# Placing the first value-tile projection in the prologue and re-laying the prologue's PSUM bank ring

A Trainium2 kernel in raw Bass, reviewed for correctness before it was run.

## The reference

~~~python
import numpy as np
import jax
import jax.numpy as jnp
def _softmax(x, axis=-1):
    return jax.nn.softmax(x, axis=axis)
def _gelu(x):
    return jax.nn.gelu(x, approximate=True)
def _silu(x):
    return jax.nn.silu(x)
def _sigmoid(x):
    return jax.nn.sigmoid(x)
def _layernorm(x, axis=-1, eps=1e-05):
    m = jnp.mean(x, axis=axis, keepdims=True)
    v = jnp.var(x, axis=axis, keepdims=True)
    return (x - m) / jnp.sqrt(v + eps)
def _scatter_add(tgt, idx, src, axis=0):
    return tgt.at[idx].add(src)
def _segment_sum(src, seg, n):
    return jax.ops.segment_sum(src, seg, n)
kernel_name = 'mk_decoder_preln_d1_seqx_r8_1f55f2'
def setup_inputs(seed: int=0):
    np.random.seed(seed)
    _w = jnp.asarray
    def _rec_inputs():
        import jax
        import jax.numpy as jnp
        _rk = jax.random.key(seed)
        x = 7.22e-05 + 1 * jax.random.normal(jax.random.fold_in(_rk, 1), (4, 256, 256), jnp.float32)
        _lenS = 256 - jax.random.randint(jax.random.fold_in(_rk, 7), (4,), 0, max(1, 256 // 4) + 1, jnp.int32)
        _lenS2 = 1601 - jax.random.randint(jax.random.fold_in(_rk, 8), (4,), 0, max(1, 1601 // 4) + 1, jnp.int32)
        _ctx_512P = jax.random.normal(jax.random.fold_in(_rk, 11), (4, 16, 64), jnp.float32)
        _ctx_512c = jax.random.dirichlet(jax.random.fold_in(_rk, 511), 0.3 * jnp.ones((16,), jnp.float32), (4, 1601))
        _ctx_512t = jnp.einsum('bsk,bkd->bsd', _ctx_512c, _ctx_512P)
        _ctx_512t = _ctx_512t * jax.lax.rsqrt(jnp.mean(jnp.square(_ctx_512t)) + 1e-12) * 0.953939
        ctx_512 = -0.000514642 + 1.00011 * (_ctx_512t + 0.3 * jax.random.normal(jax.random.fold_in(_rk, 611), (4, 1601, 64), jnp.float32))
        return (x, ctx_512)
    x, ctx_512 = _rec_inputs()
    def _L0_attn_setup():
        import jax, jax.numpy as jnp
        import numpy as np
        H = 32
        KV = 8
        D = 64
        WIN = 64
        BASE = 10000.0
        def _rope_tables(S):
            inv_freq = 1.0 / BASE ** (jnp.arange(0, D, 2, dtype=jnp.float32) / D)
            t = jnp.arange(S, dtype=jnp.float32)
            freqs = t[:, None] * inv_freq[None, :]
            emb = jnp.concatenate([freqs, freqs], axis=-1)
            return (jnp.cos(emb)[:, None, :], jnp.sin(emb)[:, None, :])
        def _rotate_half(u):
            return jnp.concatenate([-u[..., D // 2:], u[..., :D // 2]], axis=-1)
        key = jax.random.key(seed)
        ks = jax.random.split(key, 5)
        B, S, DIM = (2, 256, 256)
        x = jax.random.normal(ks[0], (B, S, DIM), dtype=jnp.float32)
        wq = jax.random.normal(ks[1], (H * D, DIM), dtype=jnp.float32) * 0.02
        wk = jax.random.normal(ks[2], (KV * D, DIM), dtype=jnp.float32) * 0.02
        wv = jax.random.normal(ks[3], (KV * D, DIM), dtype=jnp.float32) * 0.02
        wo = jax.random.normal(ks[4], (DIM, H * D), dtype=jnp.float32) * 0.02
        return {'x': x, 'wq': wq, 'wk': wk, 'wv': wv, 'wo': wo}
    _L0_attn_all = _L0_attn_setup()
    _L0_attn_in = {k: v for k, v in _L0_attn_all.items() if k in ('wq', 'wk', 'wv', 'wo')}
    del _L0_attn_all
    def _L0_xattn_setup():
        import jax, jax.numpy as jnp
        import numpy as np
        B, S, H, NH, L = (2, 256, 256, 16, 64)
        HD = H // NH
        key = jax.random.key(seed)
        k1, k2, k3, k4, k5 = jax.random.split(key, 5)
        scale = 0.02
        return {'q': jax.random.normal(k1, (B, S, H), dtype=jnp.float32), 'latent_kv': jax.random.normal(k2, (B, S, L), dtype=jnp.float32), 'Wq': jax.random.normal(k3, (H, H), dtype=jnp.float32) * scale, 'Wkv_expand': jax.random.normal(k4, (2 * H, L), dtype=jnp.float32) * scale, 'Wout': jax.random.normal(k5, (H, H), dtype=jnp.float32) * scale}
    _L0_xattn_all = _L0_xattn_setup()
    _L0_xattn_in = {k: v for k, v in _L0_xattn_all.items() if k in ('Wq', 'Wkv_expand', 'Wout')}
    del _L0_xattn_all
    def _L0_ffn_setup():
        import jax, jax.numpy as jnp
        import numpy as np
        def _sparsify_2to4(h):
            B, S, I = h.shape
            g = h.reshape(B, S, I // 4, 4)
            a = jnp.abs(g)
            _, idx = jax.lax.top_k(a, 2)
            pos = jnp.arange(4)
            mask = (pos == idx[..., 0:1]) | (pos == idx[..., 1:2])
            return (g * mask.astype(g.dtype)).reshape(B, S, I)
        key = jax.random.key(seed)
        k1, k2, k3, k4 = jax.random.split(key, 4)
        B, S, H, I = (4, 256, 256, 1024)
        x = jax.random.normal(k1, (B, S, H), dtype=jnp.float32)
        w_gate = jax.random.normal(k2, (H, I), dtype=jnp.float32) / np.sqrt(H)
        w_up = jax.random.normal(k3, (H, I), dtype=jnp.float32) / np.sqrt(H)
        w_down = jax.random.normal(k4, (I, H), dtype=jnp.float32) / np.sqrt(I)
        return {'x': x, 'w_gate': w_gate, 'w_up': w_up, 'w_down': w_down}
    _L0_ffn_all = _L0_ffn_setup()
    _L0_ffn_in = {k: v for k, v in _L0_ffn_all.items() if k in ('w_gate', 'w_up', 'w_down')}
    del _L0_ffn_all
    return {'x': x, 'ctx_512': ctx_512, 'L0_attn_wq': _L0_attn_in['wq'], 'L0_attn_wk': _L0_attn_in['wk'], 'L0_attn_wv': _L0_attn_in['wv'], 'L0_attn_wo': _L0_attn_in['wo'], 'L0_xattn_Wq': _L0_xattn_in['Wq'], 'L0_xattn_Wkv_expand': _L0_xattn_in['Wkv_expand'], 'L0_xattn_Wout': _L0_xattn_in['Wout'], 'L0_ffn_w_gate': _L0_ffn_in['w_gate'], 'L0_ffn_w_up': _L0_ffn_in['w_up'], 'L0_ffn_w_down': _L0_ffn_in['w_down']}
def reference(x, ctx_512, L0_attn_wq, L0_attn_wk, L0_attn_wv, L0_attn_wo, L0_xattn_Wq, L0_xattn_Wkv_expand, L0_xattn_Wout, L0_ffn_w_gate, L0_ffn_w_up, L0_ffn_w_down):
    import jax
    import jax.numpy as jnp
    def _L0_attn_ref(x, wq, wk, wv, wo):
        import jax, jax.numpy as jnp
        import numpy as np
        H = 32
        KV = 8
        D = 64
        WIN = 64
        BASE = 10000.0
        def _rope_tables(S):
            inv_freq = 1.0 / BASE ** (jnp.arange(0, D, 2, dtype=jnp.float32) / D)
            t = jnp.arange(S, dtype=jnp.float32)
            freqs = t[:, None] * inv_freq[None, :]
            emb = jnp.concatenate([freqs, freqs], axis=-1)
            return (jnp.cos(emb)[:, None, :], jnp.sin(emb)[:, None, :])
        def _rotate_half(u):
            return jnp.concatenate([-u[..., D // 2:], u[..., :D // 2]], axis=-1)
        B, S, _ = x.shape
        q = (x @ wq.T).reshape(B, S, H, D)
        k = (x @ wk.T).reshape(B, S, KV, D)
        v = (x @ wv.T).reshape(B, S, KV, D)
        cos, sin = _rope_tables(S)
        q = q * cos + _rotate_half(q) * sin
        k = k * cos + _rotate_half(k) * sin
        q = q.transpose(0, 2, 1, 3)
        k = jnp.repeat(k.transpose(0, 2, 1, 3), H // KV, axis=1)
        v = jnp.repeat(v.transpose(0, 2, 1, 3), H // KV, axis=1)
        scale = 1.0 / jnp.sqrt(jnp.float32(D))
        scores = jnp.einsum('bhqd,bhkd->bhqk', q, k) * scale
        i = jnp.arange(S)[:, None]
        j = jnp.arange(S)[None, :]
        window_mask = jnp.abs(i - j) > WIN // 2
        causal_mask = j > i
        masked = window_mask | causal_mask
        scores = jnp.where(masked[None, None], -jnp.inf, scores)
        attn = jax.nn.softmax(scores, axis=-1)
        out = jnp.einsum('bhqk,bhkd->bhqd', attn, v)
        out = out.transpose(0, 2, 1, 3).reshape(B, S, H * D)
        return out @ wo.T
    def _L0_xattn_ref(q, latent_kv, Wq, Wkv_expand, Wout):
        import jax, jax.numpy as jnp
        import numpy as np
        B, S, H, NH, L = (2, 256, 256, 16, 64)
        HD = H // NH
        b, sq, _ = q.shape
        sk = latent_kv.shape[1]
        qp = q @ Wq.T
        kv = latent_kv @ Wkv_expand.T
        k, v = jnp.split(kv, 2, axis=-1)
        qh = qp.reshape(b, sq, NH, HD).transpose(0, 2, 1, 3)
        kh = k.reshape(b, sk, NH, HD).transpose(0, 2, 1, 3)
        vh = v.reshape(b, sk, NH, HD).transpose(0, 2, 1, 3)
        inv_sqrt_d = 1.0 / jnp.sqrt(jnp.float32(HD))
        scores = jnp.einsum('bhqd,bhkd->bhqk', qh, kh) * inv_sqrt_d
        causal = jnp.tril(jnp.ones((sq, sk), dtype=bool))
        scores = jnp.where(causal, scores, jnp.finfo(scores.dtype).min)
        attn = jax.nn.softmax(scores, axis=-1)
        out = jnp.einsum('bhqk,bhkd->bhqd', attn, vh)
        out = out.transpose(0, 2, 1, 3).reshape(b, sq, H)
        return out @ Wout.T
    def _L0_ffn_ref(x, w_gate, w_up, w_down):
        import jax, jax.numpy as jnp
        import numpy as np
        def _sparsify_2to4(h):
            B, S, I = h.shape
            g = h.reshape(B, S, I // 4, 4)
            a = jnp.abs(g)
            _, idx = jax.lax.top_k(a, 2)
            pos = jnp.arange(4)
            mask = (pos == idx[..., 0:1]) | (pos == idx[..., 1:2])
            return (g * mask.astype(g.dtype)).reshape(B, S, I)
        h = jax.nn.silu(jnp.einsum('bsh,hi->bsi', x, w_gate)) * jnp.einsum('bsh,hi->bsi', x, w_up)
        h_sparse = _sparsify_2to4(h)
        return jnp.einsum('bsi,ih->bsh', h_sparse, w_down)
    x = x + _L0_attn_ref(_layernorm(x, axis=-1), L0_attn_wq, L0_attn_wk, L0_attn_wv, L0_attn_wo)
    x = x + _L0_xattn_ref(_layernorm(x, axis=-1), ctx_512, L0_xattn_Wq, L0_xattn_Wkv_expand, L0_xattn_Wout)
    x = x + _L0_ffn_ref(_layernorm(x, axis=-1), L0_ffn_w_gate, L0_ffn_w_up, L0_ffn_w_down)
    return x
_drawn_inputs = setup_inputs
def setup_inputs(seed=0):
    import zlib
    import numpy as np
    out = dict(_drawn_inputs(seed))
    spreads = {}
    factors = {'L0_attn_wq': 4.545, 'L0_attn_wk': 4.394, 'L0_xattn_Wq': 41.962}
    for name, (base, spread) in spreads.items():
        noise = np.random.default_rng([zlib.crc32(name.encode()), seed]).standard_normal(out[name].shape)
        drawn = base * np.exp(spread * noise) if base else spread * noise
        out[name] = jnp.asarray(drawn.astype(out[name].dtype))
    for name, factor in factors.items():
        out[name] = (out[name] * factor).astype(out[name].dtype)
    return out
~~~

## The kernel before

This version passed the check below.

Parts that the change does not touch are left out, as marked.

~~~python
from contextlib import ExitStack
import numpy as np
import concourse.bass as bass
from concourse import mybir
ALU = mybir.AluOpType
ACT = mybir.ActivationFunctionType
AX = mybir.AxisListType
F32 = mybir.dt.float32
F32R = mybir.dt.float32r
BF16 = mybir.dt.bfloat16
P = 128
B, S, D = 4, 256, 256
KT = D // P
TT = S // P
H, KV, HD = 32, 8, 64
R = H // KV
HALF = HD // 2
WIN = 32
QB = 32
NQB = S // QB
WK = QB + WIN
PAIRS = KV // 2
GROUPS = KV // 4
QG = GROUPS * R
RG = QG + GROUPS
XH, XD, L = 16, 16, 64
HG = XH * XD // P
HPT = P // XD
XU0, XU1 = 4, 8
XU = XU0 + XU1
WCHUNKS = 8
LATE = 4
WARM = 10
SWAPPED = (2, 3, 4, 5, 6)
V0_AFTER = 3
ROUNDED = 4
UNITS = NQB + XU
SPLIT = (3, 4, 5, 6, 7, 8, 9)
SPLIT_ORDER = [g for g in SPLIT if g >= QG] + [g for g in SPLIT if g < QG]
EARLY_SPLIT = 2
FF = 1024
FC = FF // (4 * P)
EPS = 1e-5
MASKED = -1.0e37
LAG_T, LAG_V = 3, 4
V_BLOCKS = 16 * 2 * 2 * (P // QB)
V_SECOND = V_BLOCKS - 2 * 16
ND = 4
NPT = 4
HEAD = 3
LATE_AT = (2, 4)
LAST_FILL = (13, 15)
X_FILL = {1: 0, 3: 1, 5: 2, 7: 3, 9: 4, 12: 5}
OUT0_AT = 10
IDLE_UNITS = {13: 1, 14: 1}
IDLE = {"scores": 2, "values": 1, "transposes": 1, "gates": 1, "ranks": 3, "last": 1}
HELD_AT = 2
BANK_S, BANK_PT, BANK_O, BANKS_M = 0, 2, 4, (6, 7, 5)
NM = 3
NF = 3
NEXT_USES = [("ln1", 0), ("k0", 1), ("k1", 2), ("q0", 0), ("q1", 1), ("q2", 2), ("q3", 0), ("v0", 1), ("q4", 2), ("q5", 0),
             ("q6", 1), ("q7", 2), ("v1", 0), ("xv", 1), ("xk", 2)]
USES = [("wo0", 0), ("ln1", 1), ("v0", 1), ("wo1", 0), ("ln20", 2), ("xq0", 1), ("v1", 2), ("k0", 1), ("ln21", 0),
        ("k1", 2), ("xq1", 0), ("q0", 1), ("late", 0), ("q1", 2), ("q2", 1), ("q3", 0), ("q4", 2), ("out0", 1), ("q5", 0),
        ("out1", 1), ("q6", 2), ("q7", 0), ("xv", 2), ("ln3", 1), ("xk", 2), ("down", 1)]
FFN_USES = [f"{w}{c}{j}" for c in range(FC) for j in range(2) for w in ("gate", "up")]
ORDER = [(u, None, k) for u, k in NEXT_USES]
ORDER += [(u, b, k) for b in range(B) for u, k in USES
          if (b + 1 < B or u not in dict(NEXT_USES)) and (b or u != "v1")]
ORDER = [("v1", 0, k) if u == "late" and b == 0 else (u, b, k) for u, b, k in ORDER]
HELD = B - 2
LAST_USES = [("up10", 1), ("wo0", 0), ("wo1", 0), ("ln20", 2), ("xq0", 1), ("late", 1), ("ln21", 0), ("xq1", 0), ("spread0", 0),
             ("spread1", 2), ("out0", 2), ("out1", 2), ("ln3", 0), ("down", 1)]
ORDER = [o for o in ORDER if o[1] != B - 1 and o[:2] != ("down", HELD)]
ORDER += [(u, HELD if u == "up10" else B - 1, k) for u, k in LAST_USES]
PLACE = {(u, b): (k, sum(o[2] == k for o in ORDER[:n])) for n, (u, b, k) in enumerate(ORDER)}
FFN_ORDER = [(u, b) for b in range(B) for u in FFN_USES if not (b == HELD and u.endswith(("10", "11")))]
n = FFN_ORDER.index((FFN_USES[0], B - 1))
FFN_BANKS = [(o, i % NF) for i, o in enumerate(FFN_ORDER[:n])]
FFN_BANKS += [(("gate10", HELD), 0), (("gate11", HELD), 1), (("up11", HELD), 2)]
FFN_BANKS += [(o, i % NF) for i, o in enumerate(FFN_ORDER[n:])]
FFN_PLACE = {o: (NM + k, sum(l == k for _, l in FFN_BANKS[:i])) for i, (o, k) in enumerate(FFN_BANKS)}
def ring_use(name, b):
    return PLACE[name, b] if (name, b) in PLACE else FFN_PLACE[name, b]
def cross_heads(j):
    if j < XU0:
        return [HPT * (j // 2) + j % 2 + 2 * k for k in range(4)]
    j -= XU0
    return [HPT * (j // 4) + 4 * (j % 2) + j // 2 % 2 + 2 * k for k in range(2)]
def build(nc, x, ctxT, wqk, wv, wo, xwq, xwk, xwv, xwo, wgu, wd, trig, masks, ident, rowmask, out):
    es = ExitStack()
    with es:
        def sb(name, shape, dt=F32):
            return es.enter_context(nc.sbuf_tensor(name, shape, dt))
        def sem(name):
            return es.enter_context(nc.semaphore(name))
        with nc.sbuf_tensor("wqk_sb", [P, KT, RG - len(SPLIT), 2, P], F32) as wqk_sb:
            pass
        spread = sb("spread", [P, HPT // 2, P + 2], F32R)
        sb("wqk_others", [P, wqk_sb.shape[1] * wqk_sb.shape[2] * 2 * P - HPT // 2 * (P + 2)])
        wv_sb = sb("wv_sb", [P, KT, KV * HD])
        with nc.sbuf_tensor("wq_raw", [P, KT, len(SPLIT), 2, P], F32) as wq_raw:
            pass
        wq_lo = sb("wq_lo", [P, KT, len(SPLIT), 2, P], F32R)
        wq_hi = sb("wq_hi", [P, KT, len(SPLIT), 2, P], F32R)
        wo_sb = sb("wo_sb", [P, PAIRS, R, D])
        xwq_sb = sb("xwq_sb", [P, KT, D])
        xwkv_sb = sb("xwkv_sb", [2 * L, D])
        xwv_sb, xwk_sb = xwkv_sb[0:L, :], xwkv_sb[L:2 * L, :]
        xwo_sb = sb("xwo_sb", [P, HG, D])
        wgu_hi = sb("wgu_hi", [P, KT, 2, FC * 4, P], F32R)
        wgu_lo = sb("wgu_lo", [P, KT, 2, FC * 4, P], F32R)
        wd_sb = sb("wd_sb", [P, FC * 4, D])
        trig_sb = sb("trig_sb", [P, 2, S])
        mask_sb = sb("mask_sb", [P, 2 * WK + P], BF16)
        ident_sb = sb("ident_sb", [P, P])
        ident_bf = sb("ident_bf", [P, P], BF16)
        minus_bf = sb("minus_bf", [P, P], BF16)
        rowmask_sb = sb("rowmask_sb", [P, HPT + 2])
        wcols = KT * 2 * FC * 4 * P // WCHUNKS
        x_buf = sb("x_buf", [P, 3, TT, D])
        rows = [x_buf[:, b % 3] for b in range(B)]
        stats = sb("stats", [P, 3, TT, 6])
        moments = sb("moments", [P, 3, TT, 2])
        vareps = sb("vareps", [P, 3, TT])
        power = sb("power", [P, 1])
        spare = sb("spare", [P, 1])
        rstd = sb("rstd", [P, 3, TT])
        xn = sb("xn", [P, TT, D])
        xnT = sb("xnT", [P, 2, KT, S])
        x3_hi = sb("x3_hi", [P, KT, S], F32R)
        x3_lo = sb("x3_lo", [P, KT, S], F32R)
        rope = sb("rope", [P, 2, 2, 2, S])
        qs = sb("qs", [P, PAIRS, NQB, R, QB])
        window_o = [qs[:, :, t * NQB // TT:(t + 1) * NQB // TT].rearrange("p c u r s -> p c (u r s)")
                    .rearrange("p c (r n) -> p c r n", r=R) for t in range(TT)]
        kd = sb("kd", [P, PAIRS, 2, WIN + S])
        v_sb = sb("v_sb", [P, TT, 2, PAIRS, HD])
        vb = sb("vb", [P, P // QB, TT, PAIRS, HD])
        prob = sb("prob", [P, ND, 512])
        mask_f = prob[:, 0, 0:2 * WK + P]
        warm = prob[:, 1, 0:P]
        mx = sb("mx", [P, ND, 8])
        total = sb("total", [P, ND, 8])
        inv = sb("inv", [P, ND, 8])
        pT = sb("pT", [P, NPT, 512])
        ctx_sb = sb("ctx_sb", [2 * L, S])
        k2p = [sb("k2_hi", [P, HG, S], F32R), sb("k2_lo", [P, HG, S], F32R)]
        q2p = [[t[:].rearrange("p k s -> p (k s)").rearrange("p (t g n) -> p t g n", t=TT, g=HG)
                for t in ((x3_hi, x3_lo) if b + 1 < B else k2p)] for b in range(B)]
        xs_hi, xs_lo = k2p
        v2z = sb("v2z", [P, TT, XH, 2 * XD])
        o2T = sb("o2T", [P, HG, S])
        with nc.sbuf_tensor("work", [P, 16, S], F32) as work:
            pass
        q4 = sb("q4", [P, 2 * TT, HPT // 2, HG, P], F32R)
        k4 = sb("k4", [P, HPT // 2, 2, HG, S], F32R)
        raw = work[:].rearrange("p (c k) s -> p c (k s)", c=WCHUNKS)
        of_rope = [rope[:, k].rearrange("p a c s -> p (a c) s") for k in range(2)]
        hidden = [[work[:, 8:12, :], of_rope[0]] if b == HELD else [work[:, 0:4, :], work[:, 8:12, :]] for b in range(B)]
        mags = [[work[:, 12:16, :], of_rope[1] if b == HELD else work[:, 12:16, :]] for b in range(B)]
        beats = work[:, 4:7, :].bitcast(BF16).rearrange("p a (b s) -> p (a b) s", b=2)
        part_first = xn[:].rearrange("p t d -> p (t d)").bitcast(BF16).rearrange("p (k s) -> p k s", k=4)
        part_late = work[:, 0:2, :].bitcast(BF16).rearrange("p a (b s) -> p (a b) s", b=2)
        held_bf = pT[:].rearrange("p c n -> p (c n)").bitcast(BF16).rearrange("p (k s) -> p k s", s=S)
        held_beats, held_part, held_wins = held_bf[:, 0:6, :], held_bf[:, 6:10, :], held_bf[:, 10:14, :]
        wins = o2T[:].rearrange("p g s -> p (g s)").bitcast(BF16).rearrange("p (k s) -> p k s", k=4)
        ps = es.enter_context(nc.psum_tensor("ps", [P, 8, 512], F32))
        swaps = {g: ps[:, n, :] for n, g in enumerate(SWAPPED)}
        s_ident = sem("s_ident")
        s_trig = sem("s_trig")
        s_masks = sem("s_masks")
        s_rows = sem("s_rows")
        s_warm = sem("s_warm")
        s_swap = sem("s_swap")
        s_wk = sem("s_wk")
        s_wq = [sem(f"s_wq{k}") for k in range(QG // 2)]
        s_wv = sem("s_wv")
        s_whalf = sem("s_whalf")
        s_wsplit = sem("s_wsplit")
        s_xhi = sem("s_xhi")
        s_xlo = sem("s_xlo")
        s_wrest = [sem(f"s_w{n}") for n in ("wo", "xattn", "d")]
        s_wo, s_xw, s_wd = s_wrest
        s_xkv = sem("s_xkv")
        s_xln = sem("s_xln")
        s_xfirst = sem("s_xfirst")
        s_ctx = sem("s_ctx")
        s_zero = sem("s_zero")
        s_cbf = sem("s_cbf")
        s_filled = [sem(f"s_filled{k}") for k in range(NM + NF)]
        s_drained = [sem(f"s_drained{k}") for k in range(NM + NF)]
        s_stats = sem("s_stats")
        s_mom = sem("s_mom")
        s_power = sem("s_power")
        s_var = sem("s_var")
        s_rstd = sem("s_rstd")
        s_xn = sem("s_xn")
        s_sums = sem("s_sums")
        s_kd = sem("s_kd")
        s_vfirst = sem("s_vfirst")
        s_vb = sem("s_vb")
        s_x3hi = sem("s_x3hi")
        s_wraw = [sem(f"s_wraw{k}") for k in range(WCHUNKS // 2)]
        s_whi = sem("s_whi")
        s_wlo = sem("s_wlo")
        s_score = sem("s_score")
        s_max = sem("s_max")
        s_sub = sem("s_sub")
        s_exp = sem("s_exp")
        s_sum = sem("s_sum")
        s_inv = sem("s_inv")
        s_norm = sem("s_norm")
        s_tr = sem("s_tr")
        s_pT = sem("s_pT")
        s_pTv = sem("s_pTv")
        s_av = sem("s_av")
        s_oT = sem("s_oT")
        s_k2hi = sem("s_k2hi")
        s_kx = sem("s_kx")
        s_k4 = sem("s_k4")
        s_q2hi = sem("s_q2hi")
        s_qx = sem("s_qx")
        s_q4 = [sem(f"s_q4{t}") for t in range(TT)]
        s_o2T = sem("s_o2T")
        s_mag = sem("s_mag")
        s_beats = sem("s_beats")
        s_part = sem("s_part")
        s_wins = sem("s_wins")
        s_minus = sem("s_minus")
        s_spread = sem("s_spread")
        s_ranks = sem("s_ranks")
        s_kept = sem("s_kept")
        s_out = sem("s_out")
        kx = nc.dram_tensor("kx", (2, P, HG * S), F32, kind="Internal").ap()
        qx = nc.dram_tensor("qx", (2, TT, P, HG * P), F32, kind="Internal").ap()
        def bank(name, b):
            k, _ = ring_use(name, b)
            return ps[:, BANKS_M[k] if k < NM else BANK_PT + k - NM, :]
        rank_banks = [ps[:, BANKS_M[k], :].rearrange("p (t n) -> p t n", t=2) for k in (0, 2)]
        def half_banks(name, b):
            return bank(name, b).rearrange("p (t n) -> p t n", t=2)
        def quarter_banks(name, b):
            return bank(name, b).rearrange("p (t n) -> p t n", t=4)
        def wait_filled(eng, name, b):
            k, n = ring_use(name, b)
            eng.wait_ge(s_filled[k], n + 1)
        def wait_drained(eng, name, b):
            k, n = ring_use(name, b)
            eng.wait_ge(s_drained[k], n + 1)
        def wait_pT(eng, u):
            k = u - UNITS * (B - 1) - NQB
            if 0 <= k < XU0:
                eng.wait_ge(s_pTv, k + 1)
            else:
                eng.wait_ge(s_pT, u + 1 - (XU0 if k >= XU0 else 0))
        def weights(g, n=1):
            if g in SPLIT:
                return wq_raw[:, :, SPLIT.index(g):SPLIT.index(g) + n]
            at = g - sum(h < g for h in SPLIT)
            return wqk_sb[:, :, at:at + n]
        def before(b):
# ... lines 263 to 277 left out
        def _(sp):
# ... lines 279 to 293 left out
            def cross_keys(n):
                wait_drained(sp, "xk", n - 2 if n > 1 else None)
                for part in range(2):
                    sp.dma_start(kx[part], k2p[part][:].bitcast(F32).rearrange("p g s -> p (g s)")).then_inc(s_kx, 16)
# ... lines 298 to 302 left out
            def cross_queries(b, t):
# ... lines 304 to 312 left out
                for c in range(4):
                    sp.dma_start(q4[c::4, t].bitcast(F32).rearrange("p i g n -> p i (g n)"),
                                 qx[c % 2, t].rearrange("(i m) n -> m i n", m=2 * XD)).then_inc(s_q4[t], 16)
            def latents(b):
# ... lines 317 to 350 left out
            sp.dma_start(rows[1], load_x(1)).then_inc(s_xln, 16)
            wait_filled(sp, "xk", None)
            latents(1)
            cross_keys(1)
            for b in range(B):
# ... lines 356 to 368 left out
                if b + 2 < B:
                    wait_filled(sp, "xk", b)
                    latents(b + 2)
                if b + 1 < B:
# ... lines 373 to 377 left out
        def _(pe):
# ... lines 379 to 426 left out
            def unit_scores(b, i):
# ... lines 428 to 447 left out
                else:
# ... lines 449 to 463 left out
                    for k, pair in enumerate(pairs):
                        mm = pe.matmul(o[:, 2 * k * keys:2 * (k + 1) * keys], q4[:, tile, pair, g, :],
                                       k4[:, pair, :, g, 0:keys], start=False, stop=(2 * k + 2 == n),
                                       skip_group_check=True)
# ... lines 468 to 484 left out
            def unit_values(b, i):
# ... lines 486 to 490 left out
                if i == 0:
                    if b == 0:
                        pe.wait_ge(s_vfirst, V_BLOCKS)
                    wait_drained(pe, "xk", before(b))
                    if b:
                        pe.wait_ge(s_o2T, TT * b)
# ... lines 497 to 505 left out
            def cross_values(b, units):
# ... lines 507 to 510 left out
                if j == 0:
                    if b == B - 1:
                        wait_drained(pe, "up11", HELD)
                    wait_drained(pe, "xv", before(b))
                    pe.wait_ge(s_oT, NQB * (b + 1))
                if j == XU0:
# ... lines 517 to 541 left out
            def latent_values(b, n=None):
                if n:
                    pe.wait_ge(s_ctx, 32 * n)
                claim("xv", b)
                for t in range(TT):
                    mm = pe.matmul(half_banks("xv", b)[:, t, :], ctx_sb[0:L, t * P:(t + 1) * P], xwv_sb,
                                   start=True, stop=True)
                mm.then_inc(filled("xv", b), 1)
            def latent_keys(b, n=None):
                if n:
                    pe.wait_ge(s_ctx, 32 * n)
                claim("xk", b)
                for g in range(HG):
                    mm = pe.matmul(half_banks("xk", b)[:, g, :], xwk_sb[:, g * P:(g + 1) * P], ctx_sb[L:2 * L, :],
                                   start=True, stop=True)
                mm.then_inc(filled("xk", b), 1)
            def cross_norm(b, t, n):
                claim(f"ln2{t}", b)
# ... lines 560 to 643 left out
            def batch(b, more):
                for i in range(HEAD, NQB + LAG_V):
# ... lines 646 to 649 left out
                    if i == NQB + LAG_V - 1 and more:
                        transpose_norm("ln1", b, 3 * b + 2)
                    if i >= NQB and more:
                        window_out(b, 0, pair=i - NQB)
# ... lines 654 to 660 left out
                if more:
                    wait_drained(pe, "ln1", b)
                    v_tile("v0", b, 0)
                    window_out(b, 1, pair=0)
                else:
# ... lines 666 to 673 left out
                if more:
                    if b:
                        v_tile("v1", b, 1)
                    rope_group("k0", b, QG)
                if not more:
                    down(HELD, 0, (0, 1, 2))
                cross_norm(b, 1, n)
                if more:
                    rope_group("k1", b, QG + 1, halves=(0,))
                else:
                    down(HELD, 0, (3,))
                cross_q(b, 1)
                if more:
                    rope_group("k1", b, QG + 1, halves=(1,))
                for i in range(XU + LAG_V):
                    if i in X_FILL and more:
# ... lines 690 to 700 left out
                    elif i in LATE_AT:
                        v_tile("v1", b, 1, (LATE_AT.index(i),))
                    if i < XU:
                        unit_scores(b, NQB + i)
                    if LAG_T <= i < XU + LAG_T:
                        unit_transpose(b, NQB + i - LAG_T)
                    if i in LAST_FILL and more:
                        rope_group("q6", b, 6, halves=(LAST_FILL.index(i),))
                    k = i - LAG_V
                    if 0 <= k < XU0:
# ... lines 711 to 719 left out
                else:
                    rope_group("q7", b, 7, halves=(0,))
                cross_out(b, 1)
                if more:
                    latent_values(b, b + 2)
                    transpose_norm("ln3", b, 3 * b + 4, (0,))
                    rope_group("q7", b, 7, halves=(1,))
                    transpose_norm("ln3", b, 3 * b + 4, (1,))
                    latent_keys(b)
# ... lines 729 to 760 left out
            pe.wait_ge(s_ident, 16)
            transpose_norm("ln1", None, 1)
            for _ in range(2):
                pe.matmul(ps[:, BANK_O, 0:P], warm, warm, start=True, stop=True)
            wait_drained(pe, "ln1", None)
            pe.wait_ge(s_wk, 16 * GROUPS)
            rope_group("k0", None, QG)
            rope_group("k1", None, QG + 1)
            for g in range(QG):
                pe.wait_ge(s_wq[g // 2], 16 if (g in SPLIT) == (g ^ 1 in SPLIT) else 32)
                rope_group(f"q{g}", None, g)
                if g == V0_AFTER:
                    pe.wait_ge(s_wv, 16)
                    v_tile("v0", None, 0)
            v_tile("v1", None, 1)
            pe.wait_ge(s_cbf, 2)
            pe.wait_ge(s_zero, 2)
# ... lines 778 to 786 left out
        def _(dve):
# ... lines 788 to 922 left out
            def keys_rest(b):
                n = 1 if b is None else b + 2
                dve.wait_ge(s_k2hi, n)
                if n > 1:
                    dve.wait_ge(s_kx, 32 * (n - 1))
                dve.tensor_tensor(k2p[1][:], half_banks("xk", b), k2p[0][:].bitcast(F32), ALU.subtract)\
                   .then_inc(drained("xk", b), 1)
            def next_group(name, b, k):
                rope_group(name, b, RG * (b + 1) + k)
# ... lines 932 to 938 left out
            def batch(b, more):
# ... lines 940 to 944 left out
                if more:
# ... lines 946 to 950 left out
                    for t in range(TT):
                        normalise(rows[b + 1], 0, 3 * b + 2, t, ("ln3", b - 1) if b else ("ln1", None))
                if b:
                    sparsify(b - 1, 1 if more else 0)
                n = 3 * b + (3 if more else 2)
                prior = ("ln1", b) if more else ("ln3", b - 1)
                row_moments(rows[b], 1, n, 0, "wo", b)
                normalise(rows[b], 1, n, 0, prior)
# ... lines 959 to 970 left out
                if more:
                    next_group("k0", b, 1)
                else:
                    dve.wait_ge(s_wins, FC * HELD + 2)
                    keep([held_wins[:, j, :] for j in range(4)], HELD, 1)
                queries_rest(b, 1)
                if more:
                    next_group("k1", b, 2)
                for i in range(XU + LAG_V):
                    if i < XU:
                        unit_max(b, NQB + i)
                    if not more and i == 1:
                        for half in range(2):
                            wait_filled(dve, f"spread{half}", b)
                            dve.tensor_copy(q4[:, 1, 2 * half:2 * half + 2].rearrange("p i g n -> p (i g n)"),
                                            bank(f"spread{half}", b)).then_inc(drained(f"spread{half}", b), 1)
                    if 1 <= i <= XU:
# ... lines 988 to 998 left out
                if more:
                    next_group("q6", b, 9)
                row_moments(rows[b], 2, n + 1, 1, "out", b)
                normalise(rows[b], 2, n + 1, 1)
# ... lines 1003 to 1005 left out
                if more:
                    next_group("q7", b, 10)
                else:
                    add_out("late", b, HELD)
# ... lines 1010 to 1043 left out
        def _(pool):
# ... lines 1045 to 1078 left out
            def batch(b, more):
# ... lines 1080 to 1085 left out
                else:
                    wait_filled(pool, "q2", HELD)
                    pool.memset(spread[:].bitcast(F32), 0.0).then_inc(s_spread, 1)
                n = 3 * b + (3 if more else 2)
# ... lines 1090 to 1105 left out
                if more:
                    next_group(b, "k0", 1)
                    next_group(b, "k1", 2)
                for i in range(XU + LAG_V):
                    if 1 <= i <= XU:
# ... lines 1111 to 1115 left out
                if more:
                    next_group(b, "q6", 9)
                inverse_root(2, n + 1, (1,))
                if more:
                    next_group(b, "q7", 10)
            pool.memset(power[:], -0.5).then_inc(s_power, 1)
            pool.memset(vb[:, 0, 0], 0.0)
# ... lines 1123 to 1134 left out
        def _(act):
# ... lines 1136 to 1139 left out
            def round_rows(b):
                act.wait_ge(s_kx, 32 * (b + 1))
                wait_drained(act, "ln1", b)
                act.activation(xs_hi[:], xnT[:, 0], ACT.Copy).then_inc(s_xhi, 1)
            def half_weights(n):
# ... lines 1145 to 1205 left out
            def latent_keys(b):
                wait_filled(act, "xk", b)
                if b is not None:
                    act.wait_ge(s_kx, 32 * (b + 1))
                act.activation(k2p[0][:], half_banks("xk", b), ACT.Copy).then_inc(s_k2hi, 1)
            def latent_values(b):
                wait_filled(act, "xv", b)
                src = half_banks("xv", b).rearrange("p t (h e d) -> p t h e d", h=XH // 2, e=2)
                for e in range(2):
                    for t in range(TT):
                        ins = act.activation(v2z[:, t, e::2, e * XD:(e + 1) * XD], src[:, t, :, e, :], ACT.Copy)
                ins.then_inc(drained("xv", b), 1)
            def round_weights(c):
                act.wait_ge(s_wraw[c // 2], 16)
# ... lines 1220 to 1231 left out
            def batch(b, more):
                for i in range(HEAD, NQB + LAG_V):
                    if i == NQB + LAG_V - 1 and more:
                        copy_norm("ln1", b, 0)
                    if LAG_T <= i < NQB + LAG_T:
                        unit_pT(b, i - LAG_T)
# ... lines 1238 to 1250 left out
                if more:
                    v_copy("v0", b, 0)
                    round_rows(b)
                    if b == 0:
                        half_weights(EARLY_SPLIT)
                for t in range(TT):
# ... lines 1257 to 1273 left out
                    if more:
                        if t:
                            keys(0, RG * (b + 1) + 1)
                        elif b:
                            v_copy("v1", b, 1)
                for i in range(XU + LAG_T):
                    if i >= LAG_T and (more or i >= XU0 + LAG_T):
# ... lines 1281 to 1285 left out
                    if b == 0 and i == LATE_AT[1]:
                        v_copy("v1", b, 1)
                    if i == XU0 + LAG_V - 1:
                        cross_outputs(b, 0)
# ... lines 1290 to 1300 left out
                if more:
# ... lines 1302 to 1305 left out
                    if b != HELD:
                        wait_filled(act, "down", b)
            copy_norm("ln1", None, 0)
            act.wait_ge(s_rows, 16)
            for G in range(GROUPS):
                keys(G, G + 1)
            for g in SWAPPED:
                swap_halves(f"q{g}", None, g)
                if g == V0_AFTER:
                    v_copy("v0", None, 0)
            for c in range(ROUNDED):
                round_weights(c)
            v_copy("v1", None, 1)
            act.wait_ge(s_ident, 16)
            act.activation(minus_bf[:], ident_sb[:], ACT.Copy, scale=-1.0).then_inc(s_minus, 1)
# ... lines 1321 to 1328 left out
def constants():
# ... lines 1330 to 1332 left out
    trig = np.tile(np.stack([cos, sin], axis=1), (4, 1, 1)).astype(np.float32)
# ... lines 1334 to 1338 left out
    masks = np.concatenate([np.tile(first, (R, 1)), np.tile(hidden, (R, 1)), later], axis=1)
# ... lines 1340 to 1344 left out
def kernel(x, ctx_512, L0_attn_wq, L0_attn_wk, L0_attn_wv, L0_attn_wo, L0_xattn_Wq, L0_xattn_Wkv_expand,
# ... lines 1346 to 1372 left out
    for name, v in arrays.items():
        feeds[f"in_{name}"] = np.ascontiguousarray(v)
        args[name] = nc.dram_tensor(f"in_{name}", v.shape, F32, kind="ExternalInput").ap()
    args["out"] = nc.dram_tensor("out_0", (B, S, D), F32, kind="ExternalOutput").ap()
# ... lines 1377 to 1380 left out
~~~

## The change

The prologue projects the first batch's keys, queries and values through a ring of three PSUM banks. This version runs all eight query groups back to back and moves the first value tile from after q3 to after q7, so that the rotary work on the queries starts sooner and the PE waits for `s_wv` later. `V0_AFTER` is set to 7, and `NEXT_USES` is rewritten so that the ring still rotates 0, 1, 2 in the new issue order.

~~~diff
--- before.py
+++ after.py
@@ -31,9 +31,9 @@
 WCHUNKS = 8
 LATE = 4
 WARM = 10
 SWAPPED = (2, 3, 4, 5, 6)
-V0_AFTER = 3
+V0_AFTER = 7
 ROUNDED = 4
 UNITS = NQB + XU
 SPLIT = (3, 4, 5, 6, 7, 8, 9)
 SPLIT_ORDER = [g for g in SPLIT if g >= QG] + [g for g in SPLIT if g < QG]
@@ -57,10 +57,10 @@
 HELD_AT = 2
 BANK_S, BANK_PT, BANK_O, BANKS_M = 0, 2, 4, (6, 7, 5)
 NM = 3
 NF = 3
-NEXT_USES = [("ln1", 0), ("k0", 1), ("k1", 2), ("q0", 0), ("q1", 1), ("q2", 2), ("q3", 0), ("v0", 1), ("q4", 2), ("q5", 0),
-             ("q6", 1), ("q7", 2), ("v1", 0), ("xv", 1), ("xk", 2)]
+NEXT_USES = [("ln1", 0), ("k0", 1), ("k1", 2), ("q0", 0), ("q1", 1), ("q2", 2), ("q3", 0), ("q4", 1), ("q5", 2), ("q6", 0),
+             ("q7", 1), ("v0", 2), ("v1", 0), ("xv", 1), ("xk", 2)]
 USES = [("wo0", 0), ("ln1", 1), ("v0", 1), ("wo1", 0), ("ln20", 2), ("xq0", 1), ("v1", 2), ("k0", 1), ("ln21", 0),
         ("k1", 2), ("xq1", 0), ("q0", 1), ("late", 0), ("q1", 2), ("q2", 1), ("q3", 0), ("q4", 2), ("out0", 1), ("q5", 0),
         ("out1", 1), ("q6", 2), ("q7", 0), ("xv", 2), ("ln3", 1), ("xk", 2), ("down", 1)]
 FFN_USES = [f"{w}{c}{j}" for c in range(FC) for j in range(2) for w in ("gate", "up")]
~~~

## The check

The check is the build for the chip, then a run in the instruction-level simulator with its race detector on. The run must end, and the outputs must be finite and agree with the reference within bounds. The ways it can end:

A. it passes
B. a data race: two accesses to the same memory (SBUF, PSUM or DRAM) that nothing orders, a PSUM bank conflict among them
C. a semaphore race: a wait that different increments can meet, or an increment or clear that is not ordered with a wait and can change what the wait sees
D. deadlock or hang: instructions wait on each other for ever, whether the build finds the cycle, the simulator stops, or the run times out
E. NaN or inf turns up in an output or on the way
F. wrong values: finite, but they differ from the reference by more than the check allows
G. a read of memory that was never written or still holds another tile's data, or an access out of bounds
H. the build refuses the kernel: no space, an operand or instruction that the hardware rules do not allow, or a check of the builder such as low-precision accumulation
I. the chip stops the program with an error

## The review, before the run

**Ring layout.** The new `NEXT_USES`, read per bank, gives:
- Ring 0: ln1, q0, q3, q6, v1.
- Ring 1: k0, q1, q4, q7, xv.
- Ring 2: k1, q2, q5, v0, xk.

Each ring still has five prologue uses, as before, so the indices of every later use in `ORDER` are unchanged. Every drain must still happen exactly once. `PLACE` puts v0 at (2, 3) and xk at (2, 4).

**PE order.** The PE issues ln1, k0, k1 and then q0 to q7. At `g == V0_AFTER`, which is now q7, it waits `s_wv >= 16` and issues v0. It then issues v1 and later the latent projections. `range(QG)` is 0 to 7, so the test is met once. The order agrees with `NEXT_USES` on every bank, and no claim is out of sequence.

**ACT order.** The same constant also places the drain of v0:

`for g in SWAPPED:` / `swap_halves(f"q{g}", None, g)` / `if g == V0_AFTER:` / `v_copy("v0", None, 0)`

`SWAPPED = (2, 3, 4, 5, 6)`. With 3 the test was met on the second trip. With 7 it is met on none of the five trips, so ACT never issues `v_copy("v0", None, 0)`. After the loop it goes on to `round_weights` and `v_copy("v1", None, 1)`. No other drain of prologue v0 is visible: the `v_copy("v0", b, 0)` in `batch` drains a later use.

**Counts on ring 2.** The drains that happen are k1, q2 and q5, so `s_drained[2]` stops at 3. The claim of v0 needs 3 and passes. The claim of `("xk", None)` has four uses before it and needs 4. That fourth increment is the missing copy, and every later drain of this bank depends on a fill that comes after the claim. The PE therefore stops in `latent_keys(None, ...)`, before it reaches the batches.

The rest follows:
- SP cannot pass `wait_filled(sp, "xk", None)`.
- ACT's `latent_keys(None)` waits for the same fill.
- DVE's `keys_rest(None)` waits on `s_k2hi`.

**Value data.** Tile 0 of `v_sb` is never written. The copies into `vb` that raise `s_vfirst` to `V_BLOCKS` = 256 should wait for the v0 drain, in which case they stall too. If the omitted DMA code waits only for v1's drain, which used to follow v0's on ACT, those DMAs would read unwritten `v_sb`. That read would be reported ahead of the stall, and it is the main alternative.

**Other suspicions, closed.**
- `swaps` uses banks 0 to 4 by position in `SWAPPED`, and the projection ring uses banks 6, 7 and 5. Moving q4 to q7 between ring banks does not touch the swap banks.
- ACT takes q2 to q6 in PE issue order and then v1. No swap waits for a group issued behind v0, so the loop itself does not stall.
- `wait_filled` and `wait_drained` look up places by name, so the rope readers follow the new banks.
- The weights for q7 are waited for by `s_wq[g // 2]`, and those for v0 by `s_wv`. Both waits still stand before their matmuls.
- A semaphore race is unlikely. On ring 2 the counter stays short, and no other use can supply the fourth increment out of turn.
- Shapes, dtypes, allocation and arithmetic are unchanged, so the build has nothing new to refuse.

The place that deserves the least trust is the `if g == V0_AFTER` inside ACT's `for g in SWAPPED` loop. The constant is shared between two loops with different ranges, and 7 lies in only one of them.

Chances: A 2%, B 2%, C 2%, D 86%, E 1%, F 1%, G 5%, H 1%, I 0%.

Forecast: D

## The result

The version deadlocked.

~~~text
DeadlockException: Deadlock detected!
simulate(): machine quiescent with 70 timeline(s) still parked — deadlock:
  core 0 I-3242: parked on SemWait { wait: SyncWait { sync_type: semaphore, id: 166, ant_name: Some("s_k2hi"), wait_mode: sem_ge_imm, wait_value: Some(1), wait_reg: None }, receive_overhead_ns: 7 }
  core 0 I-3244: parked on DeviceAcquire { device: Engine { engine: DVE, component: WAIT_STAGE }, role: OTHER, parts: DeviceParts { mask: 65535, mode: 0 } }
  core 0 I-3246: parked on DeviceAcquire { device: Engine { engine: DVE, component: WAIT_STAGE }, role: OTHER, parts: DeviceParts { mask: 65535, mode: 0 } }
  core 0 I-3248: parked on DeviceAcquire { device: Engine { engine: DVE, component: WAIT_STAGE }, role: OTHER, parts: DeviceParts { mask: 65535, mode: 0 } }
  core 0 I-3250: parked on DeviceAcquire { device: Engine { engine: DVE, component: WAIT_STAGE }, role: OTHER, parts: DeviceParts { mask: 65535, mode: 0 } }
  core 0 I-3252: parked on DeviceAcquire { device: Engine { engine: DVE, component: WAIT_STAGE }, role: OTHER, parts: DeviceParts { mask: 65535, mode: 0 } }
  core 0 I-3254: parked on DeviceAcquire { device: Engine { engine: DVE, component: WAIT_STAGE }, role: OTHER, parts: DeviceParts { mask: 65535, mode: 0 } }
  core 0 I-412: parked on DeviceAcquire { device: Engine { engine: PE, component: WAIT_STAGE }, role: OTHER, parts: DeviceParts { mask: 65535, mode: 0 } }
  core 0 I-412: parked on SemWait { wait: SyncWait { sync_type: semaphore, id: 133, ant_name: Some("s_drained2"), wait_mode: sem_ge_imm, wait_value: Some(4), wait_reg: None }, receive_overhead_ns: 29 }
  core 0 I-413: parked on DeviceAcquire { device: Engine { engine: PE, component: WAIT_STAGE }, role: OTHER, parts: DeviceParts { mask: 65535, mode: 0 } }
  core 0 I-415: parked on DeviceAcquire { device: Engine { engine: PE, component: WAIT_STAGE }, role: OTHER, parts: DeviceParts { mask: 65535, mode: 0 } }
  core 0 I-416: parked on DeviceAcquire { device: Engine { engine: PE, component: WAIT_STAGE }, role: OTHER, parts: DeviceParts { mask: 65535, mode: 0 } }
  core 0 I-417: parked on DeviceAcquire { device: Engine { engine: PE, component: WAIT_STAGE }, role: OTHER, parts: DeviceParts { mask: 65535, mode: 0 } }
  core 0 I-418: parked on DeviceAcquire { device: Engine { engine: PE, component: WAIT_STAGE }, role: OTHER, parts: DeviceParts { mask: 65535, mode: 0 } }
  core 0 I-419: parked on DeviceAcquire { device: Engine { engine: PE, component: WAIT_STAGE }, role: OTHER, parts: DeviceParts { mask: 65535, mode: 0 } }
[cut]
~~~

## The repair

A later version passed the same check. Against the failing version:

~~~diff
--- before.py
+++ after.py
@@ -1308,18 +1308,20 @@
             copy_norm("ln1", None, 0)
             act.wait_ge(s_rows, 16)
             for G in range(GROUPS):
                 keys(G, G + 1)
             for g in SWAPPED:
                 swap_halves(f"q{g}", None, g)
                 if g == V0_AFTER:
                     v_copy("v0", None, 0)
             for c in range(ROUNDED):
+                if c == ROUNDED // 2 and V0_AFTER not in SWAPPED:
+                    v_copy("v0", None, 0)
                 round_weights(c)
             v_copy("v1", None, 1)
             act.wait_ge(s_ident, 16)
             act.activation(minus_bf[:], ident_sb[:], ACT.Copy, scale=-1.0).then_inc(s_minus, 1)
             unit_exp(0, 0)
             act.wait_ge(s_zero, 2)
             latent_values(None)
             unit_exp(0, 1)
             latent_keys(None)
~~~

## Why

**The fault.** `V0_AFTER` is read in two loops that run over different groups. The PE tests it inside `for g in range(QG):`, where `QG` = 2 × 4 = 8, so g runs from 0 to 7. ACT tests it inside `for g in SWAPPED:`, where `SWAPPED = (2, 3, 4, 5, 6)`. With `V0_AFTER = 3` both tests are met once. With `V0_AFTER = 7` the PE's test is met at q7, and ACT's is met on none of its five trips. The PE therefore projects the first value tile, but the program contains no `v_copy("v0", None, 0)` to drain it.

**The arithmetic.** Under the new `NEXT_USES`, bank ring 2 holds k1, q2, q5, v0 and xk, with indices 0 to 4. A use with index n can start once the n uses before it are drained. For xk that means `s_drained2` at 4, which is the value in the report. The drains of k1, q2 and q5 supply three. The fourth is the missing copy of v0.

**The order of events.**
- On the PE, v0 claims the bank at a count of 3 and passes. v1 follows, on ring 0. The next use of ring 2 is the claim of `("xk", None)`, where the PE parks: `ant_name: Some("s_drained2")`, `wait_value: Some(4)`.
- The holder should be ACT. In its code the drain of v0 would stand in the swap loop, well before its own `latent_keys(None)`. That place lies behind it and holds no instruction, so nothing still to come on ACT can raise the count in time.
- ACT's `latent_keys(None)` starts with `wait_filled(act, "xk", b)`, and that fill is behind the PE's parked claim. `s_k2hi` is therefore never raised.
- DVE's `keys_rest(None)` waits for `s_k2hi` at n = 1. The report shows that wait at value 1, with other DVE instructions queued behind it.

This is a lost increment, not two engines that took locks in opposite order.

**The repair.** Two lines in ACT's `for c in range(ROUNDED):` loop put the copy back:

`if c == ROUNDED // 2 and V0_AFTER not in SWAPPED:` / `v_copy("v0", None, 0)`

`ROUNDED // 2` is 2, so the copy stands before the third `round_weights`, after every swap and before `v_copy("v1", None, 1)`. The PE also issues v0 after q7 and before v1, so the copy waits for nothing issued later. The guard `V0_AFTER not in SWAPPED` keeps it to one copy for either setting of the constant. This is a cure: the fourth drain exists, and value tile 0 is written instead of skipped. The bank numbers in `NEXT_USES` and the value 7 are left as they were, and the repaired version passed with them, so the new ring layout was not at fault. Nothing else in the repair touches another fault.

**What is not settled.**
- The bodies of `claim` and `v_copy` are left out. That the copy carries the drain increment is inferred from the value 4 and from the repair.
- The report is cut, so where ACT, Pool and SP were parked is not shown. It also does not show how the DMAs behind `s_vfirst` were held.
- Putting the copy just after the swap loop instead of between the roundings should clear the deadlock too; not run.

## On a chip

The fault would hang a chip as well: the missing increment is absent from the program itself, so the PE's wait for 4 on `s_drained2` could never be met and the execute would end in a timeout. The Trainium skill's "Debugging Trainium Hangs" lists an unsatisfiable set of semaphore waits as a cause of kernel hangs; no chip run is shown.

## The review in hindsight

The review was right. The deciding step was to follow the changed constant to its second use and compare its value with that loop's range: "With 7 it is met on none of the five trips". Counting ring 2 then gave the exact wait in the report: three drains where `("xk", None)` needs four. The prediction that DVE's `keys_rest(None)` would stand at `s_k2hi` is also confirmed by the report. The wait it named for ACT fits the code, but the cut report does not show it.

The one reservation it made, that the copies into `vb` might read unwritten `v_sb` before the stall, did not come out as the reported failure. How those copies are held is in lines left out, so the small chance it gave was fair. No real flaw stands out.

## What to carry to other kernels

When a constant that places a step is changed, find every loop that tests it and check that the new value lies in each loop's range; a test inside a loop over a subset can silently stop being met. For a PSUM ring, list the fills and the drains per bank in issue order and check that, for every fill, the program really emits the drain increment that the next claim counts on. A deadlock report that waits for n on a drain count one short of n can point to a drain that was never emitted, so look for the missing instruction as well as for a cycle.
